# A change to a kernel

A Trainium2 kernel in raw Bass. Each change is traced through the code before it is run; then its result is given, and at the end why.

## The inputs

From the reference program:

~~~python
kernel_name = 'mk_audio_tower_d1_tok_audfeat512_r4_856cc3'
~~~

The reference program's inputs, by name, type and shape:

~~~text
x: float32 [16, 750, 128]
L0_tok_weight1: float32 [2, 128]
L0_attn_gamma: float32 [128]
L0_attn_beta: float32 [128]
L0_attn_wq: float32 [128, 128]
L0_attn_bq: float32 [128]
L0_attn_wk: float32 [128, 128]
L0_attn_bk: float32 [128]
L0_attn_wv: float32 [128, 128]
L0_attn_bv: float32 [128]
L0_attn_wp: float32 [128, 128]
L0_attn_bp: float32 [128]
L0_ffn_gate_w: float32 [128, 16]
L0_ffn_gate_b: float32 [16]
L0_ffn_shared_w1: float32 [128, 192]
L0_ffn_shared_b1: float32 [192]
L0_ffn_shared_w2: float32 [96, 128]
L0_ffn_shared_b2: float32 [128]
L0_ffn_shared_act: float32 [5]
L0_ffn_expert_w1: float32 [16, 128, 192]
L0_ffn_expert_b1: float32 [16, 192]
L0_ffn_expert_w2: float32 [16, 96, 128]
L0_ffn_expert_b2: float32 [16, 128]
L0_ffn_expert_act: float32 [16, 5]
~~~

## The kernel

This version passes the check below. Parts that the changes do not touch are left out, as marked.

~~~python
from contextlib import ExitStack
import concourse.bass as bass
from concourse import mybir
F32 = mybir.dt.float32
I32 = mybir.dt.int32
U32 = mybir.dt.uint32
BF16 = mybir.dt.bfloat16
ALU = mybir.AluOpType
ACT = mybir.ActivationFunctionType
AX = mybir.AxisListType.X
LN_EPS = 1e-5
GN_EPS = 1e-3
GN_GROUPS = 8
TOP_K = 2
class Turn:
    def __init__(self, c, m=None, step=1):
        self.c, self.m, self.step = c, m, step
        self.first = c if m is None else None
        self.n = c if m is None else m * step + c
        self.parity, self.half = self.place(2), self.round(2)
    def place(self, buffers):
        return self.c % buffers
    def round(self, buffers):
        return self.c // buffers if self.m is None else self.m * (self.step // buffers) + self.c // buffers
    def next(self):
        return Turn(self.c + 1, self.m, self.step)
    def reuses(self, buffers):
        return self.first is None or self.first >= buffers
def wait_done(eng, sem, per_turn, n, lag=0):
    value = (n + (1 - lag)) * per_turn
    if not isinstance(value, int) or value > 0:
        eng.wait_ge(sem, value)
def hold(eng, held):
    eng.sem_inc(held, 1)
class Steps:
    def __init__(self, sem, per_turn):
        self.sem, self.per_turn = sem, per_turn
    def begin(self, eng, n):
        self.eng, self.n, self.k = eng, n, 0
    def did(self, ins):
        ins.then_inc(self.sem, 1)
        self.k += 1
        assert self.k <= self.per_turn
    def settle(self):
        self.eng.wait_ge(self.sem, self.n * self.per_turn + self.k)
    def end(self):
        assert self.k == self.per_turn, (self.k, self.per_turn)
def audio_tower(nc, a, out):
    x = a["x"]
    B, ROWS, D = x.shape
    POOL = a["L0_tok_weight1"].shape[0]
    L = ROWS // POOL
    J = 3
    P = L // J
    E = a["L0_ffn_gate_w"].shape[1]
    HID = a["L0_ffn_shared_w2"].shape[0]
    N = B * L
    SCALE = float(D) ** -0.5
    XROW = POOL * D
    GC = D // GN_GROUPS
    assert P * J == L and D == 128 and P <= 128
    TILE = 256
    HALVES = TILE // 128
    NT = (TOP_K * N + E * (TILE - 1)) // TILE
    CAP = N + TILE
    PAD_ROW = E * CAP
    ROW = D + 2
    DEST, WEIGHT = D, D + 1
    SKIP = 1 << 20
    RING = 8
    ZRING = 4
    W2 = 2 * HID
    COLS = W2 + D
    B_G, U_ADD, ALPHA, ALPHA_B, G_LO, G_HI, U_LO, U_HI = range(COLS, COLS + 8)
    WP = COLS + 8
    with ExitStack() as ctx:
        def sb(name, shape, dt=F32):
            return ctx.enter_context(nc.sbuf_tensor(name, shape, dt))
        def sem(name):
            return ctx.enter_context(nc.semaphore(name))
        routed = nc.dram_tensor("routed", [E * CAP + TILE, ROW], F32, kind="Internal").ap()
        slots = nc.dram_tensor("slots", [TOP_K * N, D], F32, kind="Internal").ap()
        bank = [ctx.enter_context(nc.psum_tensor(f"bank{i}", [128, 512], F32)) for i in range(8)]
        ident = sb("ident", [128, 128])
        group_avg = sb("group_avg", [128, 128])
        before = sb("before", [128, 128], BF16)
        ones_bf = sb("ones_bf", [128, 128], BF16)
# ... lines 88 to 91 left out
        eps = sb("eps", [128, 2])
# ... lines 93 to 96 left out
        wq = sb("wq", [128, D])
        wk = sb("wk", [128, D])
# ... lines 99 to 102 left out
        vec = sb("vec", [128, 8])
        GAMMA, BETA, BQ, BK, BV, BQS = range(6)
# ... lines 105 to 114 left out
        nb1 = sb("nb1", [128, 2, J])
        nb2 = sb("nb2", [128, 2, J])
        h0 = sb("h0", [128, 2, J * D])
        st1 = sb("st1", [128, 2, J * 6])
        mv1 = sb("mv1", [128, 2, J * 2])
        rs1 = sb("rs1", [128, 2, 2 * J])
        ln1 = sb("ln1", [128, 2, J * D])
        gst = sb("gst", [128, 2, 8])
        gsm = sb("gsm", [128, 2, 2])
        gco = sb("gco", [128, 2, 12])
        hT = sb("hT", [128, 2, L])
        qT = sb("qT", [128, 2, L])
        kT = sb("kT", [128, 2, L])
        vs = sb("vs", [128, 2, J * D])
        nmax = sb("nmax", [128, 2, J])
        rsum = sb("rsum", [128, 2, J])
        rinv = sb("rinv", [128, 2, J])
        probs = sb("probs", [128, J, L])
        probsT = sb("probsT", [128, J, L])
        res = sb("res", [128, 2, J * D])
        h1 = sb("h1", [128, 2, J * D])
# ... lines 136 to 146 left out
        mask = sb("mask", [128, 2, J * E], BF16)
# ... lines 148 to 151 left out
        H1 = sb("H1", [128, B * J * D])
# ... lines 153 to 174 left out
        s_held_dve = sem("held_dve")
# ... lines 176 to 183 left out
        s_h0 = sem("pooled")
        ln1_stats = Steps(sem("ln1_stats"), 2 * J)
        ln1_rstd = Steps(sem("ln1_rstd"), 2)
        s_ln1 = sem("ln1_applied")
        s_lnT = sem("ln1_transposed")
        gn_stats = Steps(sem("gn_channel_stats"), 3)
        s_group = sem("gn_group_means")
        gn_var = Steps(sem("gn_variance"), 2)
        gn_rstd = Steps(sem("gn_rstd"), 2)
        gn_coef = Steps(sem("gn_coefficients"), 3)
        s_hT = sem("h_ready")
        s_q = sem("q_product")
        s_k = sem("k_product")
        s_v = sem("v_product")
        s_qkv = sem("qkv_in_sbuf")
        s_S = sem("scores")
        s_nmax = sem("row_maxima")
        s_exp = sem("probabilities")
        s_PT = sem("probabilities_transposed")
        s_PTs = sem("transposed_in_sbuf")
        s_O = sem("attention_out")
        s_hback = sem("h_token_major")
        s_res = sem("residual_ready")
        s_rinv = sem("row_sums_inverted")
        s_h1 = sem("h1_ready")
        s_h1kept = [sem(f"h1_kept{q}") for q in range(2)]
# ... lines 210 to 212 left out
        s_resid = sem("pooled_with_out_bias")
        s_nb1 = sem("ln1_offsets")
# ... lines 215 to 221 left out
        topw = Steps(sem("top_weights_and_mask"), 5)
        s_rank = sem("ranks")
# ... lines 224 to 255 left out
        def cols(t, b):
            return t[:, b.parity, :]
        psF, psG = bank[0], bank[0][:, 384:386]
        psQ, psK, psV = bank[1], bank[4], bank[3]
        psO = bank[3]
        psS = [bank[4], bank[5], bank[1]]
        psPT = [bank[6], bank[7]]
        psH = bank[5]
        psX = bank[2]
        psR = bank[2][:, 0:J * E]
        psTot = bank[2][:, J * E:(J + 1) * E]
# ... lines 267 to 269 left out
        N_CONST = 20
        N_PARAMS = 13
        N_EXPW = 10
        SETUP_ATTENTION = 5
        SETUP_ABS = 7
        TABLE_COLUMNS = 23
        CL = 2 * (E + 1)
        shared_pack = pack[:, E * WP:(E + 1) * WP]
        def w1_of(w, two):
            return w[:, 0:W2].rearrange("d (i two) -> d two i", two=2)[:, two, :]
# ... lines 280 to 283 left out
        def attention_iterations(eng, body):
            lo, hi = 3, B - 5
            assert (hi - lo) % 2 == 0
            def edge(i):
                body(*(Turn(n) if 0 <= n < B else None for n in (i + 3, i + 2, i + 1, i, i - 1, i - 2)))
            for i in range(-3, lo):
                edge(i)
            with eng.Fori(0, (hi - lo) // 2) as m:
                for i in (lo, lo + 1):
                    body(*(Turn(n, m, 2) for n in (i + 3, i + 2, i + 1, i, i - 1, i - 2)))
            for i in range(hi, B + 2):
                edge(i)
# ... lines 296 to 298 left out
            def edge(u):
                sh = Turn(u // 4) if u // 4 < B else None
                before_ = Turn(u // 4 - 1) if u % 4 == 0 and u > 0 and u // 4 <= B else None
                body(*(Turn(n) if 0 <= n < NT else None for n in (u, u - 1, u - 2, u - 3)), u % 4, sh, before_)
# ... lines 303 to 310 left out
        def batches(eng, body):
            for n in range(ZRING):
                body(Turn(n))
            with eng.Fori(0, (B - ZRING) // ZRING) as m:
                for n in range(ZRING, 2 * ZRING):
                    body(Turn(n, m, ZRING))
        def write_pads(eng, first):
            eng.wait_ge(s_ends, 1)
            for e in range(first, E, 2):
                r = eng.value_load(ends[0:1, e:e + 1], min_val=0, max_val=E * CAP - TILE)
                eng.dma_start(routed[bass.ds(r, TILE), :].rearrange("(p h) c -> p (h c)", h=HALVES), pads[:]).then_inc(s_pad, 16)
        def setup_dve_done(eng):
            eng.wait_ge(setup_dve.sem, setup_dve.per_turn)
# ... lines 324 to 334 left out
            def load_x(b):
                wait_done(sp, s_mul, 1, b.n, 2)
                sp.dma_start(xin[0:P, b.parity, :], x[bass.ds(b.n, 1)].rearrange("o (p r) d -> p (o r d)", p=P)).then_inc(s_x[b.parity], 16)
            def keep(a, b, c, d, k, r):
                if a:
                    if a.first == 0:
                        load_x(a)
                    if a.first != B - 1:
                        load_x(a.next())
                if k:
                    wait_done(sp, s_x2t, 1, k.n)
                    sp.dma_start(X2T[:, bass.ds(k.n * L, L)], cols(x2t, k)).then_inc(s_x2kept[k.parity], 16)
                if d:
                    wait_done(sp, s_h1, J, d.n)
                    sp.dma_start(H1[0:P, bass.ds(d.n * (J * D), J * D)], h1[0:P, d.parity, :]).then_inc(s_h1kept[d.parity], 16)
# ... lines 350 to 357 left out
            def load_tile(x, h, g, y, part, sh, shp):
                if x:
                    q = x.place(RING)
                    if x.reuses(RING):
                        sp.wait_ge(s_back[q], x.round(RING) * (16 * HALVES))
                    r = sp.value_load(where[0:1, bass.ds(x.n, 1)], min_val=0, max_val=PAD_ROW)
                    sp.dma_start(xs[:, q, :], routed[bass.ds(r, TILE), :].rearrange("(p h) c -> p (h c)", h=HALVES)).then_inc(s_xs[q], 16)
                    w = sp.value_load(where[0:1, bass.ds(x.n + 128, 1)], min_val=0, max_val=(E - 1) * WP)
                    sp.dma_start(wt[:, q, :], pack[:, bass.ds(w, WP)]).then_inc(s_xs[q], 16)
# ... lines 367 to 369 left out
            def load_slots(b):
                wait_done(sp, s_zz, 1, b.n, ZRING)
                q = b.place(ZRING)
                sp.dma_start(z[0:P, q], slots.rearrange("(s n) d -> n s d", s=TOP_K)[bass.ds(b.n * L, L)]
                             .rearrange("(p j) s d -> p s j d", p=P)).then_inc(s_z[q], 16)
            batches(sp, load_slots)
        @block.gpsimd
        def _(pool):
# ... lines 378 to 408 left out
            def rows_out(a, b, c, d, k, r):
# ... lines 410 to 434 left out
                if a:
                    wait_done(pool, s_h0, 1, a.n)
                    hold(pool, s_held_pool)
                    pool.tensor_tensor(H1[0:P, bass.ds(a.n * (J * D), J * D)].rearrange("p (j d) -> p j d", j=J), h0[0:P, a.parity, :].rearrange("p (j d) -> p j d", j=J),
                                       out_bias[0:P, :].unsqueeze(1).broadcast_to([P, J, D]), ALU.add).then_inc(s_resid, 1)
            attention_iterations(pool, rows_out)
            def scatter_tile(x, h, g, y, part, sh, shp):
                if y:
                    q = y.place(RING)
                    wait_done(pool, s_ys, HALVES, y.n)
                    hold(pool, s_held_pool)
                    for h in range(HALVES):
                        pool.indirect_dma_start(out=slots[:, :], out_offset=bass.IndirectOffsetOnAxis(ap=xs[:, q, h * ROW + DEST:h * ROW + DEST + 1].bitcast(I32), axis=0),
                                                in_=ys[:, q, h * D:(h + 1) * D], in_offset=None,
                                                bounds_check=TOP_K * N - 1, oob_is_err=False).then_inc(s_back[q], 16)
            tile_iterations(pool, scatter_tile)
            def add_slots(b):
                q = b.place(ZRING)
                pool.wait_ge(s_z[q], (b.round(ZRING) + 1) * 16)
                wait_done(pool, s_fin, 1, b.n, 2)
                pool.tensor_tensor(zz[0:P, b.parity, :], z[0:P, q, 0], z[0:P, q, 1], ALU.add).then_inc(s_zz, 1)
            batches(pool, add_slots)
        @block.tensor
        def _(pe):
            pe.wait_ge(s_const, N_CONST)
            pe.wait_ge(s_params, 16 * N_PARAMS)
            pe.transpose(bank[0][:, 0:D], wv[:], ident[:]).then_inc(s_setup_pe, 1)
            pe.wait_ge(setup_dve.sem, 2)
            pe.matmul(bank[1][:, 0:D], wvT[:], wp[:], start=True, stop=True)
            pe.matmul(bank[1][:, D:2 * D], bv_cols[:], wp[:], start=True, stop=True).then_inc(s_setup_pe, 1)
            pe.wait_ge(setup_dve.sem, SETUP_ATTENTION)
            def body(a, b, c, d, k, r):
                if r:
                    wait_done(pe, topw.sem, topw.per_turn, r.n)
                    mk = mask[0:P, r.parity, :]
                    for j in range(J):
# ... lines 471 to 473 left out
                    for j in range(J):
                        last = pe.matmul(psTot[:, :], ones_bf[0:P, :], mk[:, j * E:(j + 1) * E], start=(j == 0), stop=(j == J - 1))
                    last.then_inc(s_rank, 1)
                if d:
                    def transpose_probs(j):
                        pe.wait_ge(s_exp, d.n * J + (j + 1))
                        if j == 2:
                            pe.wait_ge(s_PTs, d.n * J + 1)
                        elif d.reuses(1):
                            pe.wait_ge(s_PTs, d.n * J - j)
                        for i in range(J):
                            last = pe.transpose(psPT[j % 2][0:P, i * P:(i + 1) * P], probs[0:P, j, i * P:(i + 1) * P], ident[0:P, 0:P])
                        last.then_inc(s_PT, 1)
                    def attend(j):
                        wait_done(pe, s_PTs, 1, d.n * J + j)
                        if j == 0:
                            wait_done(pe, s_qkv, 3, *((c.n,) if c else (d.n,)))
                        for i in range(J):
                            last = pe.matmul(psO[0:P, j * D:(j + 1) * D], probsT[0:P, j, i * P:(i + 1) * P], vs[0:P, d.parity, i * D:(i + 1) * D],
                                             start=(i == 0), stop=(i == J - 1))
                        last.then_inc(s_O, 1)
                    transpose_probs(0)
                    transpose_probs(1)
                    wait_done(pe, s_exp, J, d.n)
                    for j in range(J):
                        last = pe.transpose(psH[0:P, j * D:(j + 1) * D], hT[:, d.parity, j * P:(j + 1) * P], ident[:])
                    last.then_inc(s_hback, 1)
                if c:
                    wait_done(pe, s_hT, 1, c.n)
                    wait_done(pe, s_exp, J, c.n, 1)
                    pe.matmul(psQ[:, 0:L], wq[:], cols(hT, c), start=True, stop=True).then_inc(s_q, 1)
                    pe.matmul(psK[:, 0:L], wk[:], cols(hT, c), start=True, stop=True).then_inc(s_k, 1)
                if d:
                    transpose_probs(2)
                if c:
                    wait_done(pe, s_h1, J, c.n, 2)
                    for j in range(J):
                        last = pe.matmul(psV[0:P, j * D:(j + 1) * D], hT[:, c.parity, j * P:(j + 1) * P], wvp[:], start=True, stop=True)
                    last.then_inc(s_v, 1)
                if b:
                    wait_done(pe, s_ln1, J, b.n)
                    wait_done(pe, s_hT, 1, b.n, 1)
                    for j in range(J):
                        last = pe.transpose(psF[:, j * P:(j + 1) * P], ln1[0:P, b.parity, j * D:(j + 1) * D], ident[0:P, 0:P])
                    last.then_inc(s_lnT, 1)
                if k:
                    wait_done(pe, s_ln2, J, k.n)
                    if k.reuses(1):
                        pe.wait_ge(place.sem, (k.n - 1) * place.per_turn + 2)
                    for j in range(J):
                        last = pe.transpose(psX[:, j * P:(j + 1) * P], xrow[0:P, k.parity, j * TOP_K * ROW:j * TOP_K * ROW + D], ident[0:P, 0:P])
                    last.then_inc(s_x2T, 1)
                if d:
                    attend(0)
                    attend(1)
                if b:
                    wait_done(pe, gn_stats.sem, gn_stats.per_turn, b.n)
                    pe.matmul(psG, group_avg[:], gst[:, b.parity, 6:8], start=True, stop=True).then_inc(s_group, 1)
                if d:
                    attend(2)
                if k:
                    wait_done(pe, s_x2t, 1, k.n)
                    for j in range(J):
                        last = pe.matmul(psL[0:P, j * E:(j + 1) * E], x2t[:, k.parity, j * P:(j + 1) * P], gate_w[:], start=True, stop=True)
                    last.then_inc(s_gate, 1)
                if c:
                    wait_done(pe, s_qkv, 3, c.n)
                    wait_done(pe, s_res, 1, c.n, 1)
                    for j in range(J):
                        pe.matmul(psS[j][0:P, 0:L], qT[:, c.parity, j * P:(j + 1) * P], cols(kT, c), start=True, stop=True).then_inc(s_S, 1)
            attention_iterations(pe, body)
            pe.wait_ge(s_expw, 16 * N_EXPW)
            wait_done(pe, place.sem, place.per_turn, B - 1)
            b1v = b1[:].rearrange("e (i two) -> e two i", two=2)
            for two in range(2):
                last = pe.transpose(bank[2][0:HID, two * 32:two * 32 + E + 1], b1v[:, two, :], ident[0:E + 1, 0:E + 1])
            last.then_inc(s_setup_pe, 1)
            pe.wait_ge(table.sem, TABLE_COLUMNS)
            pe.matmul(where_row, tab[:, 0:1], ident[:], start=True, stop=True)
            pe.matmul(where_exp, tab[:, 1:2], ident[:], start=True, stop=True).then_inc(s_row, 1)
            for q in range(2):
                pe.wait_ge(s_x2kept[q], 16 * (B // 2))
            setup_dve_done(pe)
            wait_done(pe, table.sem, table.per_turn, 0)
            def tile(x, h, g, y, part, sh, shp):
                if h:
# ... lines 560 to 562 left out
                    for two in range(2):
                        last = pe.matmul(psHid[h.parity][0:HID, two * TILE:(two + 1) * TILE], w1_of(wt[:, q, :], two), xt[:, h.parity, :], start=True, stop=True)
                    last.then_inc(s_hid, 1)
                if x:
                    q = x.place(RING)
                    pe.wait_ge(s_xs[q], (x.round(RING) + 1) * 32)
                    wait_done(pe, s_xt, 1, x.n, 2)
                    for k in range(HALVES):
                        last = pe.transpose(psXT[x.parity][:, k * 128:(k + 1) * 128], xs[:, q, k * ROW:k * ROW + D], ident[:])
                    last.then_inc(s_xT, 1)
                if y:
                    q = y.place(RING)
# ... lines 575 to 594 left out
        def _(act):
# ... lines 596 to 609 left out
            act.wait_ge(setup_dve.sem, SETUP_ATTENTION)
            def rstd(steps, b, out_ln, out_rstd, var, scale, eps_col):
                steps.begin(act, b.n)
                steps.did(act.activation(out_ln, var, ACT.Ln, scale=scale, bias=eps_col))
                steps.settle()
                steps.did(act.activation(out_rstd, out_ln, ACT.Exp, scale=-0.5))
                steps.end()
            def ln_apply(b, dst, copies, stride, src, nb, rs, done):
                for j in range(J):
                    o = dst[0:P, b.parity, j * copies * stride:(j + 1) * copies * stride].rearrange("p (s c) -> p s c", s=copies)[:, :, 0:D]
                    i = src[0:P, b.parity, j * D:(j + 1) * D].unsqueeze(1).broadcast_to([P, copies, D])
                    act.activation(o, i, ACT.Identity, scale=rs[0:P, b.parity, J + j:J + j + 1], bias=nb[0:P, b.parity, j:j + 1]).then_inc(done, 1)
            def body(a, b, c, d, k, r):
                def copy_probs(j):
                    wait_done(act, s_PT, 1, d.n * J + j)
                    if d.reuses(1):
                        act.wait_ge(s_O, (d.n - 1) * J + (j + 1))
                    act.activation(probsT[0:P, j, :], psPT[j % 2][0:P, 0:L], ACT.Copy).then_inc(s_PTs, 1)
                if d:
                    copy_probs(0)
                    copy_probs(1)
                if k:
                    wait_done(act, s_nb2, 1, k.n)
                    if k.reuses(2):
                        act.wait_ge(s_scat[k.parity], k.half * (16 * J * TOP_K))
                    ln_apply(k, xrow, TOP_K, ROW, h1, nb2, rs2, s_ln2)
                if c:
                    wait_done(act, s_q, 1, c.n)
                    act.activation(cols(qT, c), psQ[:, 0:L], ACT.Identity, scale=SCALE, bias=vec[:, BQS:BQS + 1]).then_inc(s_qkv, 1)
                    wait_done(act, s_k, 1, c.n)
                    act.activation(cols(kT, c), psK[:, 0:L], ACT.Identity, bias=vec[:, BK:BK + 1]).then_inc(s_qkv, 1)
                if d:
                    copy_probs(2)
                if c:
                    wait_done(act, s_v, 1, c.n)
                    act.activation(vs[0:P, c.parity, :], psV[0:P, 0:J * D], ACT.Copy).then_inc(s_qkv, 1)
                if k:
                    wait_done(act, s_x2T, 1, k.n)
                    if k.reuses(2):
                        act.wait_ge(s_x2kept[k.parity], k.half * 16)
                    act.activation(cols(x2t, k), psX[:, 0:L], ACT.Copy).then_inc(s_x2t, 1)
                if a:
                    wait_done(act, ln1_stats.sem, ln1_stats.per_turn, a.n)
                    rs = rs1[0:P, a.parity, :]
                    rstd(ln1_rstd, a, rs[:, 0:J], rs[:, J:2 * J], mv1[0:P, a.parity, :].rearrange("p (j s) -> p s j", s=2)[:, 1, :], 1.0, eps[0:P, 0:1])
                if b:
                    wait_done(act, gn_var.sem, gn_var.per_turn, b.n)
                    g = gco[:, b.parity, :]
                    rstd(gn_rstd, b, g[:, 1:2], g[:, 2:3], g[:, 0:1], -1.0, eps[:, 1:2])
                if a:
                    wait_done(act, s_nb1, 1, a.n)
                    ln_apply(a, ln1, 1, D, h0, nb1, rs1, s_ln1)
                if b:
                    wait_done(act, gn_coef.sem, gn_coef.per_turn, b.n)
                    act.activation(cols(hT, b), psF[:, 0:L], ACT.Identity, scale=g[:, 3:4], bias=g[:, 5:6]).then_inc(s_hT, 1)
                if d:
                    wait_done(act, ln2_stats.sem, ln2_stats.per_turn, d.n)
                    rs = rs2[0:P, d.parity, :]
                    rstd(ln2_rstd, d, rs[:, 0:J], rs[:, J:2 * J], mv2[0:P, d.parity, :].rearrange("p (j s) -> p s j", s=2)[:, 1, :], 1.0, eps[0:P, 0:1])
                if k:
                    wait_done(act, topk.sem, topk.per_turn, k.n)
                    act.activation(gap[0:P, k.parity, J:2 * J], gap[0:P, k.parity, 0:J], ACT.Exp).then_inc(s_gap, 1)
                if c:
                    for j in range(J):
                        wait_done(act, s_nmax, 1, c.n * J + j)
                        if c.reuses(1):
                            act.wait_ge(s_PT, (c.n - 1) * J + (j + 1))
                        act.activation(probs[0:P, j, :], psS[j][0:P, 0:L], ACT.Exp, bias=nmax[0:P, c.parity, j:j + 1],
                                       accum_out=rsum[0:P, c.parity, j:j + 1]).then_inc(s_exp, 1)
            attention_iterations(act, body)
            write_pads(act, 1)
            act.wait_ge(setup_dve.sem, SETUP_ABS)
            act.activation(soft[:, 2 * CL:3 * CL], soft[:, CL:2 * CL], ACT.Exp).then_inc(s_soft, 1)
            act.wait_ge(s_soft, 1)
            act.activation(soft[:, 3 * CL:4 * CL], soft[:, 2 * CL:3 * CL], ACT.Ln, bias=1.0).then_inc(s_soft, 1)
            act.preload_act_table_set("sigmoid_and_others")
            setup_dve_done(act)
            def tile(x, h, g, y, part, sh, shp):
                if x:
                    wait_done(act, s_xT, 1, x.n)
                    wait_done(act, s_hid, 1, x.n, 2)
                    act.activation(xt[:, x.parity, :], psXT[x.parity][:, 0:TILE], ACT.Copy).then_inc(s_xt, 1)
                if y:
                    q = y.place(RING)
# ... lines 694 to 696 left out
                    for k in range(HALVES):
                        act.activation(ys[:, q, k * D:(k + 1) * D], psY[y.parity][:, k * D:(k + 1) * D], ACT.Copy,
                                       scale=xs[:, q, k * ROW + WEIGHT:k * ROW + WEIGHT + 1]).then_inc(s_ys, 1)
                if h:
                    w = wt[:, h.place(RING), :]
# ... lines 702 to 711 left out
            def store(b):
                wait_done(act, s_fin, 1, b.n)
                act.dma_start(out[bass.ds(b.n, 1)].rearrange("o (p j) d -> p (o j d)", p=P), fin[0:P, b.parity, :]).then_inc(s_out[b.parity], 16)
# ... lines 715 to 718 left out
        def _(dve):
# ... lines 720 to 732 left out
            assert setup.k == SETUP_ATTENTION
            def ln_stats(steps, b, src, st, mv):
                steps.begin(dve, b.n)
                for j in range(J):
                    steps.did(dve.bn_stats(st[0:P, b.parity, j * 6:(j + 1) * 6], src[0:P, b.parity, j * D:(j + 1) * D]))
                steps.settle()
                hold(dve, s_held_dve)
                for j in range(J):
                    steps.did(dve.bn_aggr(mv[0:P, b.parity, j * 2:(j + 1) * 2], st[0:P, b.parity, j * 6:(j + 1) * 6]))
                steps.end()
            def offsets(b, nb, mv, rs, done):
                dve.scalar_tensor_tensor(nb[0:P, b.parity, :], mv[0:P, b.parity, :].rearrange("p (j s) -> p s j", s=2)[:, 0, :], -1.0,
                                         rs[0:P, b.parity, J:2 * J], ALU.mult, ALU.mult).then_inc(done, 1)
            def body(a, b, c, d, k, r):
                if k:
                    wait_done(dve, ln2_rstd.sem, ln2_rstd.per_turn, k.n)
                    offsets(k, nb2, mv2, rs2, s_nb2)
                if a:
                    dve.wait_ge(s_x[a.parity], (a.half + 1) * 16)
                    wait_done(dve, s_h0, 1, a.n, 2)
                    dve.tensor_tensor(xm[0:P, a.parity, :].rearrange("p (j c) -> p j c", j=J), xin[0:P, a.parity, :].rearrange("p (j c) -> p j c", j=J),
                                      wpool[0:P, :].unsqueeze(1).broadcast_to([P, J, XROW]), ALU.mult).then_inc(s_mul, 1)
                if r:
                    wait_done(dve, s_rank, 1, r.n)
                    place.begin(dve, r.n)
                    hr = hot[0:P, r.parity, :]
# ... lines 759 to 766 left out
                    place.settle()
                    place.did(dve.tensor_copy(pos[0:P, r.parity, :], posf[0:P, :]))
                    place.end()
                if d:
                    wait_done(dve, s_hback, 1, d.n)
                    wait_done(dve, s_resid, 1, d.n)
                    dve.tensor_tensor(res[0:P, d.parity, :], psH[0:P, 0:J * D], H1[0:P, bass.ds(d.n * (J * D), J * D)], ALU.add).then_inc(s_res, 1)
                if a:
                    wait_done(dve, s_h0, 1, a.n)
                    ln_stats(ln1_stats, a, h0, st1, mv1)
                if b:
                    g, gm, gc = gst[:, b.parity, :], gsm[:, b.parity, :], gco[:, b.parity, :]
                    wait_done(dve, s_lnT, 1, b.n)
                    gn_stats.begin(dve, b.n)
                    gn_stats.did(dve.bn_stats(g[:, 0:6], psF[:, 0:L]))
                    gn_stats.settle()
                    hold(dve, s_held_dve)
                    gn_stats.did(dve.bn_aggr(g[:, 6:8], g[:, 0:6]))
                    gn_stats.settle()
                    gn_stats.did(dve.scalar_tensor_tensor(g[:, 7:8], g[:, 6:7], g[:, 6:7], g[:, 7:8], ALU.mult, ALU.add))
                    gn_stats.end()
                if a:
                    wait_done(dve, ln1_rstd.sem, ln1_rstd.per_turn, a.n)
                    offsets(a, nb1, mv1, rs1, s_nb1)
                if d:
                    wait_done(dve, s_exp, J, d.n)
                    dve.reciprocal(rinv[0:P, d.parity, :], rsum[0:P, d.parity, :]).then_inc(s_rinv, 1)
                if b:
                    wait_done(dve, s_group, 1, b.n)
                    gn_var.begin(dve, b.n)
                    gn_var.did(dve.tensor_copy(gm, psG))
                    gn_var.settle()
                    gn_var.did(dve.scalar_tensor_tensor(gc[:, 0:1], gm[:, 0:1], gm[:, 0:1], gm[:, 1:2], ALU.mult, ALU.subtract))
                    gn_var.end()
                if d:
                    wait_done(dve, s_rinv, 1, d.n)
                    if d.reuses(2):
                        dve.wait_ge(s_h1kept[d.parity], d.half * 16)
                    wait_done(dve, s_O, J, d.n)
                    for j in range(J):
                        dve.scalar_tensor_tensor(h1[0:P, d.parity, j * D:(j + 1) * D], psO[0:P, j * D:(j + 1) * D], rinv[0:P, d.parity, j:j + 1],
                                                 res[0:P, d.parity, j * D:(j + 1) * D], ALU.mult, ALU.add).then_inc(s_h1, 1)
                if b:
                    wait_done(dve, gn_rstd.sem, gn_rstd.per_turn, b.n)
                    gn_coef.begin(dve, b.n)
                    gn_coef.did(dve.tensor_tensor(gc[:, 3:4], gc[:, 2:3], vec[:, GAMMA:GAMMA + 1], ALU.mult))
                    gn_coef.settle()
                    gn_coef.did(dve.tensor_tensor(gc[:, 4:5], gm[:, 0:1], gc[:, 3:4], ALU.mult))
                    gn_coef.settle()
                    gn_coef.did(dve.tensor_tensor(gc[:, 5:6], vec[:, BETA:BETA + 1], gc[:, 4:5], ALU.subtract))
                    gn_coef.end()
                if d:
                    wait_done(dve, s_h1, J, d.n)
                    ln_stats(ln2_stats, d, h1, st2, mv2)
                if k:
# ... lines 822 to 839 left out
                if c:
                    for j in range(J):
                        wait_done(dve, s_S, 1, c.n * J + j)
                        dve.tensor_reduce(nmax[0:P, c.parity, j:j + 1], psS[j][0:P, 0:L], AX, ALU.max, negate=True).then_inc(s_nmax, 1)
                if k:
                    topk.settle()
# ... lines 846 to 863 left out
            def T(i):
                return tab[:, i * E:(i + 1) * E]
            def step(ins):
                table.did(ins)
                table.settle()
# ... lines 869 to 899 left out
            def sp(i):
                return soft[:, i * CL:(i + 1) * CL].rearrange("p (f e) -> p f e", f=2)
# ... lines 902 to 926 left out
                def clip(two, t, lo, hi, done):
                    w = wt[:, h.place(RING), :]
                    wait_done(dve, s_hid, 1, h.n)
                    wait_done(dve, s_act, 1, h.n, 2)
                    dve.tensor_scalar(t[0:HID, h.parity, :], psHid[h.parity][0:HID, two * TILE:(two + 1) * TILE], w[0:HID, lo:lo + 1], w[0:HID, hi:hi + 1],
                                      ALU.max, ALU.min).then_inc(done, 1)
# ... lines 933 to 967 left out
            def result(b):
                wait_done(dve, s_zz, 1, b.n)
                if b.reuses(2):
                    dve.wait_ge(s_out[b.parity], b.half * 16)
                dve.tensor_tensor(fin[0:P, b.parity, :], zz[0:P, b.parity, :], H1[0:P, bass.ds(b.n * (J * D), J * D)], ALU.add).then_inc(s_fin, 1)
            batches(dve, result)
    return nc
_INS = ['x', 'L0_tok_weight1', 'L0_attn_gamma', 'L0_attn_beta', 'L0_attn_wq', 'L0_attn_bq', 'L0_attn_wk', 'L0_attn_bk', 'L0_attn_wv', 'L0_attn_bv',
        'L0_attn_wp', 'L0_attn_bp', 'L0_ffn_gate_w', 'L0_ffn_gate_b', 'L0_ffn_shared_w1', 'L0_ffn_shared_b1', 'L0_ffn_shared_w2', 'L0_ffn_shared_b2',
        'L0_ffn_shared_act', 'L0_ffn_expert_w1', 'L0_ffn_expert_b1', 'L0_ffn_expert_w2', 'L0_ffn_expert_b2', 'L0_ffn_expert_act']
def kernel(**inputs):
# ... lines 979 to 984 left out
    for name in _INS:
        v = _np.ascontiguousarray(inputs[name])
        arrays[f"in_{name}"] = v
        args[name] = nc.dram_tensor(f"in_{name}", v.shape, _mybir.dt.from_np(v.dtype), kind="ExternalInput").ap()
    b, rows, d = arrays["in_x"].shape
    out = nc.dram_tensor("out", (b, rows // 2, d), _mybir.dt.float32, kind="ExternalOutput").ap()
# ... lines 991 to 994 left out
~~~

## The check

Each version is built for the chip and then run in the instruction-level simulator with its race detector on. The run must end, and the outputs must be finite and agree with the reference within bounds. A version can fail by a data race, a semaphore race, a deadlock, NaN or inf, wrong values, a read of memory that it has not written, or a refusal by the build. The simulator fills memory that was never written with NaN and refuses most reads of bytes that still belong to an earlier tile.

## Change 1, to the kernel above

~~~diff
--- before.py
+++ after.py
@@ -464,48 +464,25 @@
             pe.matmul(bank[1][:, D:2 * D], bv_cols[:], wp[:], start=True, stop=True).then_inc(s_setup_pe, 1)
             pe.wait_ge(setup_dve.sem, SETUP_ATTENTION)
             def body(a, b, c, d, k, r):
-                if r:
-                    wait_done(pe, topw.sem, topw.per_turn, r.n)
-                    mk = mask[0:P, r.parity, :]
-                    for j in range(J):
-                        for i in range(j):
-                            pe.matmul(psR[0:P, j * E:(j + 1) * E], ones_bf[0:P, 0:P], mk[:, i * E:(i + 1) * E], start=(i == 0), stop=False)
-                        pe.matmul(psR[0:P, j * E:(j + 1) * E], before[0:P, 0:P], mk[:, j * E:(j + 1) * E], start=(j == 0), stop=True)
-                    for j in range(J):
-                        last = pe.matmul(psTot[:, :], ones_bf[0:P, :], mk[:, j * E:(j + 1) * E], start=(j == 0), stop=(j == J - 1))
-                    last.then_inc(s_rank, 1)
-                if d:
-                    def transpose_probs(j):
-                        pe.wait_ge(s_exp, d.n * J + (j + 1))
-                        if j == 2:
-                            pe.wait_ge(s_PTs, d.n * J + 1)
-                        elif d.reuses(1):
-                            pe.wait_ge(s_PTs, d.n * J - j)
-                        for i in range(J):
-                            last = pe.transpose(psPT[j % 2][0:P, i * P:(i + 1) * P], probs[0:P, j, i * P:(i + 1) * P], ident[0:P, 0:P])
-                        last.then_inc(s_PT, 1)
-                    def attend(j):
-                        wait_done(pe, s_PTs, 1, d.n * J + j)
-                        if j == 0:
-                            wait_done(pe, s_qkv, 3, *((c.n,) if c else (d.n,)))
-                        for i in range(J):
-                            last = pe.matmul(psO[0:P, j * D:(j + 1) * D], probsT[0:P, j, i * P:(i + 1) * P], vs[0:P, d.parity, i * D:(i + 1) * D],
-                                             start=(i == 0), stop=(i == J - 1))
-                        last.then_inc(s_O, 1)
-                    transpose_probs(0)
-                    transpose_probs(1)
-                    wait_done(pe, s_exp, J, d.n)
-                    for j in range(J):
-                        last = pe.transpose(psH[0:P, j * D:(j + 1) * D], hT[:, d.parity, j * P:(j + 1) * P], ident[:])
-                    last.then_inc(s_hback, 1)
+                def transpose_probs(j):
+                    pe.wait_ge(s_exp, d.n * J + (j + 1))
+                    if j == 2:
+                        pe.wait_ge(s_PTs, d.n * J + 1)
+                    elif d.reuses(1):
+                        pe.wait_ge(s_PTs, d.n * J - j)
+                    for i in range(J):
+                        last = pe.transpose(psPT[j % 2][0:P, i * P:(i + 1) * P], probs[0:P, j, i * P:(i + 1) * P], ident[0:P, 0:P])
+                    last.then_inc(s_PT, 1)
+                def attend(j):
+                    wait_done(pe, s_PTs, 1, d.n * J + j)
+                    if j == 0:
+                        pe.wait_ge(s_qkv, c.n * 3 + 1 if c else (d.n + 1) * 3)
+                    for i in range(J):
+                        last = pe.matmul(psO[0:P, j * D:(j + 1) * D], probsT[0:P, j, i * P:(i + 1) * P], vs[0:P, d.parity, i * D:(i + 1) * D],
+                                         start=(i == 0), stop=(i == J - 1))
+                    last.then_inc(s_O, 1)
                 if c:
                     wait_done(pe, s_hT, 1, c.n)
-                    wait_done(pe, s_exp, J, c.n, 1)
-                    pe.matmul(psQ[:, 0:L], wq[:], cols(hT, c), start=True, stop=True).then_inc(s_q, 1)
-                    pe.matmul(psK[:, 0:L], wk[:], cols(hT, c), start=True, stop=True).then_inc(s_k, 1)
-                if d:
-                    transpose_probs(2)
-                if c:
                     wait_done(pe, s_h1, J, c.n, 2)
                     for j in range(J):
                         last = pe.matmul(psV[0:P, j * D:(j + 1) * D], hT[:, c.parity, j * P:(j + 1) * P], wvp[:], start=True, stop=True)
@@ -516,6 +493,39 @@
                     for j in range(J):
                         last = pe.transpose(psF[:, j * P:(j + 1) * P], ln1[0:P, b.parity, j * D:(j + 1) * D], ident[0:P, 0:P])
                     last.then_inc(s_lnT, 1)
+                if d:
+                    transpose_probs(0)
+                if c:
+                    if c.reuses(1):
+                        pe.wait_ge(s_exp, (c.n - 1) * J + 1)
+                    pe.matmul(psK[:, 0:L], wk[:], cols(hT, c), start=True, stop=True).then_inc(s_k, 1)
+                if d:
+                    transpose_probs(1)
+                if d:
+                    for j in range(J):
+                        last = pe.transpose(psH[0:P, j * D:(j + 1) * D], hT[:, d.parity, j * P:(j + 1) * P], ident[:])
+                    last.then_inc(s_hback, 1)
+                if d:
+                    transpose_probs(2)
+                if c:
+                    wait_done(pe, s_exp, J, c.n, 1)
+                    pe.matmul(psQ[:, 0:L], wq[:], cols(hT, c), start=True, stop=True).then_inc(s_q, 1)
+                if r:
+                    wait_done(pe, topw.sem, topw.per_turn, r.n)
+                    mk = mask[0:P, r.parity, :]
+                    for j in range(J):
+                        for i in range(j):
+                            pe.matmul(psR[0:P, j * E:(j + 1) * E], ones_bf[0:P, 0:P], mk[:, i * E:(i + 1) * E], start=(i == 0), stop=False)
+                        pe.matmul(psR[0:P, j * E:(j + 1) * E], before[0:P, 0:P], mk[:, j * E:(j + 1) * E], start=(j == 0), stop=True)
+                    for j in range(J):
+                        last = pe.matmul(psTot[:, :], ones_bf[0:P, :], mk[:, j * E:(j + 1) * E], start=(j == 0), stop=(j == J - 1))
+                    last.then_inc(s_rank, 1)
+                if b:
+                    wait_done(pe, gn_stats.sem, gn_stats.per_turn, b.n)
+                    pe.matmul(psG, group_avg[:], gst[:, b.parity, 6:8], start=True, stop=True).then_inc(s_group, 1)
+                if d:
+                    for j in range(J):
+                        attend(j)
                 if k:
                     wait_done(pe, s_ln2, J, k.n)
                     if k.reuses(1):
@@ -523,24 +533,20 @@
                     for j in range(J):
                         last = pe.transpose(psX[:, j * P:(j + 1) * P], xrow[0:P, k.parity, j * TOP_K * ROW:j * TOP_K * ROW + D], ident[0:P, 0:P])
                     last.then_inc(s_x2T, 1)
-                if d:
-                    attend(0)
-                    attend(1)
-                if b:
-                    wait_done(pe, gn_stats.sem, gn_stats.per_turn, b.n)
-                    pe.matmul(psG, group_avg[:], gst[:, b.parity, 6:8], start=True, stop=True).then_inc(s_group, 1)
-                if d:
-                    attend(2)
+                def scores(j):
+                    pe.matmul(psS[j][0:P, 0:L], qT[:, c.parity, j * P:(j + 1) * P], cols(kT, c), start=True, stop=True).then_inc(s_S, 1)
+                if c:
+                    wait_done(pe, s_qkv, 3, c.n)
+                    wait_done(pe, s_res, 1, c.n, 1)
+                    scores(0)
                 if k:
                     wait_done(pe, s_x2t, 1, k.n)
                     for j in range(J):
                         last = pe.matmul(psL[0:P, j * E:(j + 1) * E], x2t[:, k.parity, j * P:(j + 1) * P], gate_w[:], start=True, stop=True)
                     last.then_inc(s_gate, 1)
                 if c:
-                    wait_done(pe, s_qkv, 3, c.n)
-                    wait_done(pe, s_res, 1, c.n, 1)
-                    for j in range(J):
-                        pe.matmul(psS[j][0:P, 0:L], qT[:, c.parity, j * P:(j + 1) * P], cols(kT, c), start=True, stop=True).then_inc(s_S, 1)
+                    scores(1)
+                    scores(2)
             attention_iterations(pe, body)
             pe.wait_ge(s_expw, 16 * N_EXPW)
             wait_done(pe, place.sem, place.per_turn, B - 1)
@@ -627,41 +633,43 @@
                     act.activation(probsT[0:P, j, :], psPT[j % 2][0:P, 0:L], ACT.Copy).then_inc(s_PTs, 1)
                 if d:
                     copy_probs(0)
+                if c:
+                    wait_done(act, s_v, 1, c.n)
+                    act.activation(vs[0:P, c.parity, :], psV[0:P, 0:J * D], ACT.Copy).then_inc(s_qkv, 1)
+                if d:
                     copy_probs(1)
+                if c:
+                    wait_done(act, s_k, 1, c.n)
+                    act.activation(cols(kT, c), psK[:, 0:L], ACT.Identity, bias=vec[:, BK:BK + 1]).then_inc(s_qkv, 1)
+                if d:
+                    copy_probs(2)
+                if c:
+                    wait_done(act, s_q, 1, c.n)
+                    act.activation(cols(qT, c), psQ[:, 0:L], ACT.Identity, scale=SCALE, bias=vec[:, BQS:BQS + 1]).then_inc(s_qkv, 1)
+                if b:
+                    wait_done(act, gn_var.sem, gn_var.per_turn, b.n)
+                    g = gco[:, b.parity, :]
+                    rstd(gn_rstd, b, g[:, 1:2], g[:, 2:3], g[:, 0:1], -1.0, eps[:, 1:2])
                 if k:
                     wait_done(act, s_nb2, 1, k.n)
                     if k.reuses(2):
                         act.wait_ge(s_scat[k.parity], k.half * (16 * J * TOP_K))
                     ln_apply(k, xrow, TOP_K, ROW, h1, nb2, rs2, s_ln2)
-                if c:
-                    wait_done(act, s_q, 1, c.n)
-                    act.activation(cols(qT, c), psQ[:, 0:L], ACT.Identity, scale=SCALE, bias=vec[:, BQS:BQS + 1]).then_inc(s_qkv, 1)
-                    wait_done(act, s_k, 1, c.n)
-                    act.activation(cols(kT, c), psK[:, 0:L], ACT.Identity, bias=vec[:, BK:BK + 1]).then_inc(s_qkv, 1)
-                if d:
-                    copy_probs(2)
-                if c:
-                    wait_done(act, s_v, 1, c.n)
-                    act.activation(vs[0:P, c.parity, :], psV[0:P, 0:J * D], ACT.Copy).then_inc(s_qkv, 1)
+                if a:
+                    wait_done(act, ln1_stats.sem, ln1_stats.per_turn, a.n)
+                    rs = rs1[0:P, a.parity, :]
+                    rstd(ln1_rstd, a, rs[:, 0:J], rs[:, J:2 * J], mv1[0:P, a.parity, :].rearrange("p (j s) -> p s j", s=2)[:, 1, :], 1.0, eps[0:P, 0:1])
+                if b:
+                    wait_done(act, gn_coef.sem, gn_coef.per_turn, b.n)
+                    act.activation(cols(hT, b), psF[:, 0:L], ACT.Identity, scale=g[:, 3:4], bias=g[:, 5:6]).then_inc(s_hT, 1)
                 if k:
                     wait_done(act, s_x2T, 1, k.n)
                     if k.reuses(2):
                         act.wait_ge(s_x2kept[k.parity], k.half * 16)
                     act.activation(cols(x2t, k), psX[:, 0:L], ACT.Copy).then_inc(s_x2t, 1)
                 if a:
-                    wait_done(act, ln1_stats.sem, ln1_stats.per_turn, a.n)
-                    rs = rs1[0:P, a.parity, :]
-                    rstd(ln1_rstd, a, rs[:, 0:J], rs[:, J:2 * J], mv1[0:P, a.parity, :].rearrange("p (j s) -> p s j", s=2)[:, 1, :], 1.0, eps[0:P, 0:1])
-                if b:
-                    wait_done(act, gn_var.sem, gn_var.per_turn, b.n)
-                    g = gco[:, b.parity, :]
-                    rstd(gn_rstd, b, g[:, 1:2], g[:, 2:3], g[:, 0:1], -1.0, eps[:, 1:2])
-                if a:
                     wait_done(act, s_nb1, 1, a.n)
                     ln_apply(a, ln1, 1, D, h0, nb1, rs1, s_ln1)
-                if b:
-                    wait_done(act, gn_coef.sem, gn_coef.per_turn, b.n)
-                    act.activation(cols(hT, b), psF[:, 0:L], ACT.Identity, scale=g[:, 3:4], bias=g[:, 5:6]).then_inc(s_hT, 1)
                 if d:
                     wait_done(act, ln2_stats.sem, ln2_stats.per_turn, d.n)
                     rs = rs2[0:P, d.parity, :]
@@ -747,11 +755,32 @@
                 if k:
                     wait_done(dve, ln2_rstd.sem, ln2_rstd.per_turn, k.n)
                     offsets(k, nb2, mv2, rs2, s_nb2)
+                if b:
+                    g, gm, gc = gst[:, b.parity, :], gsm[:, b.parity, :], gco[:, b.parity, :]
+                    wait_done(dve, s_lnT, 1, b.n)
+                    gn_stats.begin(dve, b.n)
+                    gn_stats.did(dve.bn_stats(g[:, 0:6], psF[:, 0:L]))
+                    gn_stats.settle()
+                    hold(dve, s_held_dve)
+                    gn_stats.did(dve.bn_aggr(g[:, 6:8], g[:, 0:6]))
+                    gn_stats.settle()
+                    gn_stats.did(dve.scalar_tensor_tensor(g[:, 7:8], g[:, 6:7], g[:, 6:7], g[:, 7:8], ALU.mult, ALU.add))
+                    gn_stats.end()
                 if a:
                     dve.wait_ge(s_x[a.parity], (a.half + 1) * 16)
                     wait_done(dve, s_h0, 1, a.n, 2)
                     dve.tensor_tensor(xm[0:P, a.parity, :].rearrange("p (j c) -> p j c", j=J), xin[0:P, a.parity, :].rearrange("p (j c) -> p j c", j=J),
                                       wpool[0:P, :].unsqueeze(1).broadcast_to([P, J, XROW]), ALU.mult).then_inc(s_mul, 1)
+                if d:
+                    wait_done(dve, s_exp, J, d.n)
+                    dve.reciprocal(rinv[0:P, d.parity, :], rsum[0:P, d.parity, :]).then_inc(s_rinv, 1)
+                if d:
+                    wait_done(dve, s_hback, 1, d.n)
+                    wait_done(dve, s_resid, 1, d.n)
+                    dve.tensor_tensor(res[0:P, d.parity, :], psH[0:P, 0:J * D], H1[0:P, bass.ds(d.n * (J * D), J * D)], ALU.add).then_inc(s_res, 1)
+                if a:
+                    wait_done(dve, s_h0, 1, a.n)
+                    ln_stats(ln1_stats, a, h0, st1, mv1)
                 if r:
                     wait_done(dve, s_rank, 1, r.n)
                     place.begin(dve, r.n)
@@ -767,30 +796,6 @@
                     place.settle()
                     place.did(dve.tensor_copy(pos[0:P, r.parity, :], posf[0:P, :]))
                     place.end()
-                if d:
-                    wait_done(dve, s_hback, 1, d.n)
-                    wait_done(dve, s_resid, 1, d.n)
-                    dve.tensor_tensor(res[0:P, d.parity, :], psH[0:P, 0:J * D], H1[0:P, bass.ds(d.n * (J * D), J * D)], ALU.add).then_inc(s_res, 1)
-                if a:
-                    wait_done(dve, s_h0, 1, a.n)
-                    ln_stats(ln1_stats, a, h0, st1, mv1)
-                if b:
-                    g, gm, gc = gst[:, b.parity, :], gsm[:, b.parity, :], gco[:, b.parity, :]
-                    wait_done(dve, s_lnT, 1, b.n)
-                    gn_stats.begin(dve, b.n)
-                    gn_stats.did(dve.bn_stats(g[:, 0:6], psF[:, 0:L]))
-                    gn_stats.settle()
-                    hold(dve, s_held_dve)
-                    gn_stats.did(dve.bn_aggr(g[:, 6:8], g[:, 0:6]))
-                    gn_stats.settle()
-                    gn_stats.did(dve.scalar_tensor_tensor(g[:, 7:8], g[:, 6:7], g[:, 6:7], g[:, 7:8], ALU.mult, ALU.add))
-                    gn_stats.end()
-                if a:
-                    wait_done(dve, ln1_rstd.sem, ln1_rstd.per_turn, a.n)
-                    offsets(a, nb1, mv1, rs1, s_nb1)
-                if d:
-                    wait_done(dve, s_exp, J, d.n)
-                    dve.reciprocal(rinv[0:P, d.parity, :], rsum[0:P, d.parity, :]).then_inc(s_rinv, 1)
                 if b:
                     wait_done(dve, s_group, 1, b.n)
                     gn_var.begin(dve, b.n)
@@ -798,14 +803,9 @@
                     gn_var.settle()
                     gn_var.did(dve.scalar_tensor_tensor(gc[:, 0:1], gm[:, 0:1], gm[:, 0:1], gm[:, 1:2], ALU.mult, ALU.subtract))
                     gn_var.end()
-                if d:
-                    wait_done(dve, s_rinv, 1, d.n)
-                    if d.reuses(2):
-                        dve.wait_ge(s_h1kept[d.parity], d.half * 16)
-                    wait_done(dve, s_O, J, d.n)
-                    for j in range(J):
-                        dve.scalar_tensor_tensor(h1[0:P, d.parity, j * D:(j + 1) * D], psO[0:P, j * D:(j + 1) * D], rinv[0:P, d.parity, j:j + 1],
-                                                 res[0:P, d.parity, j * D:(j + 1) * D], ALU.mult, ALU.add).then_inc(s_h1, 1)
+                if a:
+                    wait_done(dve, ln1_rstd.sem, ln1_rstd.per_turn, a.n)
+                    offsets(a, nb1, mv1, rs1, s_nb1)
                 if b:
                     wait_done(dve, gn_rstd.sem, gn_rstd.per_turn, b.n)
                     gn_coef.begin(dve, b.n)
@@ -815,6 +815,14 @@
                     gn_coef.settle()
                     gn_coef.did(dve.tensor_tensor(gc[:, 5:6], vec[:, BETA:BETA + 1], gc[:, 4:5], ALU.subtract))
                     gn_coef.end()
+                if d:
+                    wait_done(dve, s_rinv, 1, d.n)
+                    if d.reuses(2):
+                        dve.wait_ge(s_h1kept[d.parity], d.half * 16)
+                    wait_done(dve, s_O, J, d.n)
+                    for j in range(J):
+                        dve.scalar_tensor_tensor(h1[0:P, d.parity, j * D:(j + 1) * D], psO[0:P, j * D:(j + 1) * D], rinv[0:P, d.parity, j:j + 1],
+                                                 res[0:P, d.parity, j * D:(j + 1) * D], ALU.mult, ALU.add).then_inc(s_h1, 1)
                 if d:
                     wait_done(dve, s_h1, J, d.n)
                     ln_stats(ln2_stats, d, h1, st2, mv2)
~~~

### Trace

1. Hunks in order.
 - PE body: order becomes psV (bank 3), psF (bank 0), probability transposes 0 (bank 6), psK (bank 4), transposes 1 (bank 7), psH (bank 5), transposes 2 (bank 6), psQ (bank 1), ranks (bank 2), psG (bank 0), attend 0..2 (bank 3), psX (bank 2), scores 0, gate (psL), scores 1 and 2.
 - PE waits: psK waits `s_exp >= (c.n-1)*J+1`. The `s_exp` full-turn wait before psH is gone. attend(0) waits `s_qkv >= c.n*3+1`, or `(d.n+1)*3` without c.
 - ACT body: the `s_qkv` increments become vs, kT, qT. The GroupNorm rstd moves before `ln_apply(k)`, and hT moves before x2t and the ln1 apply.
 - DVE body: gn_stats moves up, then mul, rinv, res and ln1_stats, with place(r) after them, then gn_var, nb1, gn_coef and h1.

2. Bank 3. Is psV(c) written over psO(c-2) while it is read? `wait_done(pe, s_h1, J, c.n, 2)` gives (c-1)*3: for c=2 that is 3, all of h1(0). attend(d=c-1) follows on PE. Its wait for c=5 is 16: 15 from turns 0..4 plus the first increment of turn 5. The first increment is now the `vs` copy from psV, so bank 3 has been evacuated. vs(d) came in the turn before. In the body with d=B-1 and no c, the value is 3B, all increments. `s_qkv` is raised only by ACT, so a count names exactly one copy.

3. Bank 4 is psK and psS[0]. psK(c) needs exp(c-1, j=0) finished: value (c-1)*3+1, for c=5 that is 13, four full turns plus one. The DVE maximum read the same bank earlier, because exp waits `s_nmax`. With c=0, `reuses(1)` is false and nothing came before. In the loop `first` is None, so the wait is issued. Closed.

4. Bank 5 is psH and psS[1]. Does the removed full wait expose the bank? transpose_probs(1) runs just before and waits `s_exp >= d.n*J + 2`, so exp j=1 has left bank 5. psH then feeds `res`, and the next scores(1) write follows `wait_done(pe, s_res, 1, c.n, 1)`, issued before scores(0). Closed.

5. Bank 1 is psQ and psS[2]. The psQ matmul keeps `wait_done(pe, s_exp, J, c.n, 1)`, value 3c, so exp j=2 is over. scores(2) writes after all three `s_qkv` increments, qT included. Banks 6 and 7: transposes 0 wait 3d copies, transposes 1 wait 3d-1 (bank 7's previous copy was number 3(d-1)+2 = 3d-1), and transposes 2 wait 3d+1. They hold.

6. hT. b = d+2, so ACT's hT(b) overwrites the slot that psH(d) reads in the same body. The chain is `s_hback`, awaited by DVE before res, then gn_var, gn_rstd and gn_coef(b), and ACT waits gn_coef. psQ, psK and psV of c use the other parity. Next body: hT(b') lands on c's slot. DVE's res for that turn again follows its psH, and the psQ, psK and psV reads were met through ACT's earlier `s_q`, `s_k` and `s_v` waits. Ordered.

7. Bank 0. psF(b) waits `s_hT` lag 1. DVE bn_stats reads it, and psG waits all three gn_stats steps. `start=True` on psG clears written-bits and not data, by the Trainium skill's PSUM page, and nothing later accumulates onto psF. ACT reads psF after gn_coef, which follows DVE's copy of psG. Closed.

8. Bank 2. Ranks now come after d's transposes. Their predecessor psX(k of the last body) was read before `s_x2t`, on which the gate matmul waited. psX(k) waits `(k.n-1)*place.per_turn + 2`, the first two place steps of r. DVE reaches place(r) after `s_rank`, which PE raises earlier. mask(r) is rewritten by DVE only in the next body, after place(r) has seen `s_rank`.

9. psL's bank is in a line left out. The old body awaited topw(r) before any other PE write; the new one first writes banks 3 and 0. Could psL be there? In the passing order the gate matmul waited only `s_x2t`, while DVE could still read psO in bank 3 and ACT could still read psF in bank 0 (hT came after x2t). Either placement would already have collided, so the printed order speaks against both. Banks 6 and 7 are written after `s_exp(d)`, which follows nmax, issued on DVE after its topk section. Bank 2 is covered by topw.

10. Deadlock, one steady body. PE: psV and psF need the previous body only. The probability transposes need old exp. psK, psH and psQ follow, and transposes 2 need ACT copy 0. ACT: copy 0, vs, copy 1, kT, copy 2 and qT need just these. DVE: nb2 (ln2_rstd of the previous body), gn_stats (`s_lnT`), mul, rinv, res (`s_hback`), ln1_stats, place (`s_rank`) and gn_var (`s_group`). PE's ranks and psG need topw of the last body and gn_stats.

11. Second half. ACT: gn_rstd after gn_var, ln2 apply, ln1_rstd. DVE: nb1, then gn_coef; ACT hT. DVE h1 needs attend 0..2, which need only copies and vs. PE: psX needs `s_ln2` and place, both earlier. ACT x2t follows. scores(0) needs qT and res. The gate matmul needs x2t, topk needs the gate, ACT's gap needs topk, and nmax and exp follow. No cycle among the three printed engines.

12. Pool: DVE now waits `s_h0` of a before place(r), where it formerly did place(r) first. No printed DVE, ACT or PE line raises `s_h0`, so its producer sits in the part of rows_out left out. If Pool awaited place(r) ahead of pooling a, the two would block each other. The printed lines do not show that; the printed tail of rows_out only waits `s_h0` and adds out_bias. This remains unresolved.

13. Buffers across parities. gco(b): PE waits hT(b-1) before `s_lnT(b)`, which DVE awaits, so the old coefficients were read. rs1, as to DVE's read: ACT waited `s_nb1` of a-2. mv1, as to ACT's read: DVE waited ln1_rstd(a-2). vs(c): `s_v` follows h1(c-2), which follows `s_O`. kT and qT: exp(c-2) precedes them on ACT, behind nmax and `s_S`. xrow: `s_x2T(k-2)` was awaited by ACT and `s_scat` is kept. rinv keeps its `s_rinv` wait before h1.

14. Names and edges. ACT's `g` is set in the first `if b` and used in the second; DVE's gm and gc likewise. `rs` is reassigned before each use. The first body has only a=0, and every helper is called under its own condition. The final body has r=B-1 and needs topw and place.

15. Weighing: every moved PSUM access has a closing wait. The riskiest printed one is attend's bank 3 write with `s_qkv >= c.n*3+1`, closed by the vs copy now being ACT's first `s_qkv` increment. What remains is Pool's unseen order in step 12, possible but unsupported by any printed line. The forecast is a pass.

Verdict before the run: it passes the check (chance of passing: 82 in 100).

### Result

The version passed the check.

## Why change 1 passed

A near version deadlocked:

~~~text
DeadlockException: Deadlock detected!
simulate(): machine quiescent with 34 timeline(s) still parked — deadlock:
  core 0 I-1537: parked on SemWait { wait: SyncWait { sync_type: semaphore, id: 122, ant_name: Some("h_ready"), wait_mode: sem_ge_imm, wait_value: Some(1), wait_reg: None }, receive_overhead_ns: 29 }
  core 0 I-2598: parked on SemWait { wait: SyncWait { sync_type: semaphore, id: 121, ant_name: Some("gn_coefficients"), wait_mode: sem_ge_imm, wait_value: Some(3), wait_reg: None }, receive_overhead_ns: 8 }
[cut]
~~~

From that version to this one:

~~~diff
--- before.py
+++ after.py
@@ -656,11 +656,11 @@
                         act.wait_ge(s_scat[k.parity], k.half * (16 * J * TOP_K))
                     ln_apply(k, xrow, TOP_K, ROW, h1, nb2, rs2, s_ln2)
-                if b:
-                    wait_done(act, gn_coef.sem, gn_coef.per_turn, b.n)
-                    act.activation(cols(hT, b), psF[:, 0:L], ACT.Identity, scale=g[:, 3:4], bias=g[:, 5:6]).then_inc(s_hT, 1)
                 if a:
                     wait_done(act, ln1_stats.sem, ln1_stats.per_turn, a.n)
                     rs = rs1[0:P, a.parity, :]
                     rstd(ln1_rstd, a, rs[:, 0:J], rs[:, J:2 * J], mv1[0:P, a.parity, :].rearrange("p (j s) -> p s j", s=2)[:, 1, :], 1.0, eps[0:P, 0:1])
+                if b:
+                    wait_done(act, gn_coef.sem, gn_coef.per_turn, b.n)
+                    act.activation(cols(hT, b), psF[:, 0:L], ACT.Identity, scale=g[:, 3:4], bias=g[:, 5:6]).then_inc(s_hT, 1)
                 if k:
                     wait_done(act, s_x2T, 1, k.n)
~~~

In this version, as in the kernel before the change, DVE runs `offsets(a, nb1, mv1, rs1, s_nb1)`, behind `wait_done(dve, ln1_rstd.sem, ln1_rstd.per_turn, a.n)`, before `gn_coef.begin(dve, b.n)`. ACT must therefore issue `rstd(ln1_rstd, a, ...)` before it waits for `gn_coef`. In this version it does, and hT(b) follows.

The near version had those two ACT blocks swapped. Take the body with a=1, b=0. ACT parks on `gn_coefficients` >= 3, which matches I-2598. By the code, DVE parks on `ln1_rstd` >= 4, of which ACT has given 2 for turn 0. Each engine owes the other the increment that lies behind its wait. DVE's entry is not among the printed lines, so that half is likely. I-1537, `h_ready` >= 1, is likely PE at the next body's c=0, a victim of the missing hT(0).

The rule comes from the code: an engine's stream is in order, so one engine's wait must not stand before the work that the other needs to satisfy it. The kernel before the change was safe in either engine's terms: ACT had both rstd blocks and the ln1 apply before its `gn_coef` wait, and DVE had nb1 before gn_coef.

On a chip. No chip run of this version is shown, and a pass in the simulator leaves that open.

The trace in hindsight. The forecast was right. Step 11 decided it: "ACT: gn_rstd after gn_var, ln2 apply, ln1_rstd. DVE: nb1, then gn_coef; ACT hT" is exactly the order that the near version broke, though step 15 ranked the bank 3 write as riskier. The recounted values hold: 16 and 13 for c=5, 3d-1 and 3d+1 for the probability copies. Step 9 inferred psL's bank from the passing order, since its line is left out, and step 12 left Pool's order open. The pass settles both for the simulator: no bank conflict and no block between `s_h0` and place(r) arose.

To carry over. When blocks are reordered on two engines that signal each other, list for each wait what its producer must pass first, and check that the waiting engine has already issued its own share of it; here ln1_rstd(a) had to precede the gn_coef(b) wait on ACT.
